# A change to a kernel

A Trainium2 kernel in raw Bass. Each change is traced through the code before it is run; then its result is given, and at the end why.

## The kernel

This version passes the check below. Parts that the changes do not touch are left out, as marked.

~~~python
from contextlib import ExitStack
import numpy as np
import concourse.bass as bass
from concourse import mybir
F32 = mybir.dt.float32
BF16 = mybir.dt.bfloat16
I32 = mybir.dt.int32
U32 = mybir.dt.uint32
ALU = mybir.AluOpType
ACT = mybir.ActivationFunctionType
AX_X = mybir.AxisListType.X
P = 128
HEADS = 16
HD = 8
CLAMP = 10000.0
DECAY_RATE = 0.01 * 0.01
EPS = 1e-5
SCORE_LIMIT = 40.0
SUM_LIMIT = 1e16
NPART = 3
TERMS = NPART * NPART * HD
def shape_constants(S, D):
    pos = np.arange(S, dtype=np.float64) - S // 2
    rows = np.stack([np.exp(-DECAY_RATE * pos), np.exp(DECAY_RATE * pos)]).astype(np.float32)
    j, i = np.arange(P)[:, None].astype(np.float64), np.arange(P)[None, :].astype(np.float64)
    diag = np.exp(-2 * DECAY_RATE * np.maximum(j - i, 0.0))
    head_sum = np.zeros((P, 32))
    head_sum[np.arange(D), 2 * (np.arange(D) // (2 * HD)) + np.arange(D) % 2] = 1.0
    lane = np.tile(np.arange(8, dtype=np.float64), (P, 4))
    pack = np.concatenate([np.eye(P), diag, head_sum, lane, np.ones((P, 1))], axis=1).astype(np.float32)
    c = np.arange(2 * S - P, dtype=np.float64)[None, :]
    band = np.exp(-DECAY_RATE * np.abs(c - j - (S - P))).astype(np.float32)
    return rows, pack, band
def block_kernel(nc, x, Wq, Wk, Wv, Wo, Wd, Wuk, Wuv, Wr, fc1, fc2, gate_w, up_w, down_w,
                 decay_rows, const_pack, decay_band, out):
    B, S, D = x.shape
    L = Wd.shape[1]
    E, _, F2 = fc1.shape
    F = F2 // 2
    NT = S // P
    HALF = S // 2
    CT = HALF // P
    PAIRS = B * HEADS // 2
    PPB = HEADS // 2
    NCH = B * 2
    NE = E + gate_w.shape[1] // F
    SCALE = float(np.float32(1.0) / (np.sqrt(np.float32(D)) + np.float32(1e-8)))
    NORM_LIMIT = (SCORE_LIMIT / SCALE) ** 2
# ... lines 49 to 52 left out
    parts_dram = nc.dram_tensor("parts_dram", (2, NPART, B * P, 2 * S), BF16, kind="Internal").ap()
    raw_dram = nc.dram_tensor("raw_dram", (2, B * P, S), F32, kind="Internal").ap()
    with ExitStack() as ctx:
        def sb(name, shape, dt=F32):
            return ctx.enter_context(nc.sbuf_tensor(name, shape, dt))
        def sem(name):
            return ctx.enter_context(nc.semaphore(name))
# ... lines 60 to 62 left out
        qT = sb("qT", [P, B * S])
        kT = sb("kT", [P, B * S])
        qkT = (qT, kT)
# ... lines 66 to 68 left out
        probs = sb("probs", [P, 6, S])
        stage = sb("stage", [P, 2, NPART, 2 * S], BF16)
        ptmp = sb("ptmp", [P, 2, S])
        rows_sb = sb("rows_sb", [P, 2, S])
# ... lines 73 to 91 left out
        Wr_sb = sb("Wr_sb", [P, E])
        late = stage[:, :, :, :].rearrange("p k a s -> p (k a s)").bitcast(F32)
        up_sb = late[:, 0:NE * 2 * F].rearrange("p (e n) -> p e n", e=NE)
        dn_sb = late[:, NE * 2 * F:NE * (2 * F + D)].rearrange("p (e n) -> p e n", e=NE)
# ... lines 96 to 100 left out
        ones = cpk[:, 2 * P + 64:2 * P + 65]
        x_tok = probs[:, 0:B, :]
        gflat = stacks[:, :].bitcast(F32)
        g_qk = gflat[0:HD, 0:4 * S].rearrange("d (k h s) -> d k h s", k=2, h=2)
        g_band = gflat[:, 4 * S:4 * S + 2 * S - P]
        g_q = gflat[0:HD, 6 * S:6 * S + P]
        g_scores, g_probs, g_pT = probs[:, 0, :], probs[:, 1, :], probs[:, 2, :]
        g_stat = test[:, 4:8]
        NB = HALF
        ev = [gflat[:, n * NB:(n + 1) * NB] for n in range(22)]
        x_res = [ptmp[:, 0, q * NB:(q + 1) * NB] for q in range(2)]
        a_chunk = [ptmp[:, 1, q * NB:(q + 1) * NB] for q in range(2)]
        y_pre, xn, xnT, aT = ((ev[16 + n], ev[n]) for n in range(4))
        outb, silu, part_e, acc = (ev[4 + 2 * n:6 + 2 * n] for n in range(4))
        hid = ev[12:15]
        ps = ctx.enter_context(nc.psum_tensor("ps", [P, 8, HALF], F32))
# ... lines 117 to 119 left out
        s_x = [sem(f"x_loaded{b}") for b in range(B)]
        wq_turned = sem("wq_turned")
        wkv_added, fold_done, fold_copied = sem("wkv_added"), sem("fold_done"), sem("fold_copied")
        xT_ready, xT_copied = sem("xT_ready"), sem("xT_copied")
        qk_ready, qk_kept = sem("qk_ready"), sem("qk_kept")
        v_ready, v_kept, v_squared = sem("v_ready"), sem("v_kept"), sem("v_squared")
        norm_ready, norm_maxed = sem("norm_ready"), sem("norm_maxed")
        prep_chain, stage_stored = sem("prep_chain"), sem("stage_stored")
        stage_ready = [sem("stage_ready_q"), sem("stage_ready_k")]
        test_ready, test_summed, flag_ready = sem("test_ready"), sem("test_summed"), sem("flag_ready")
        pad_zeroed, pads_zeroed = sem("pad_zeroed_by_dve"), sem("pads_zeroed_by_pool")
        pool_chain = sem("pool_chain")
        pool_stored = [sem("pool_stored_q"), sem("pool_stored_k")]
        pairs_stored = sem("pairs_stored")
        stack_loaded = [sem(f"stack_loaded{u}") for u in range(3)]
        scores_ready, diag_done = sem("scores_ready"), sem("diag_done")
        score_slots_free, prob_slots_free, exp_done = sem("score_slots_free"), sem("prob_slots_free"), sem("exp_done")
        v_copied, o_evacuated, o_turned, rec_done, o_kept = (sem(n) for n in ("v_copied", "o_evacuated", "o_turned", "rec_done", "o_kept"))
        g_raw, g_loaded, g_band_in, g_dve, g_pe, g_act = (sem(n) for n in ("g_raw", "g_loaded", "g_band_in", "g_dve", "g_pe", "g_act"))
# ... lines 139 to 143 left out
        c_var, c_rstd, c_xn, c_xnT, c_xnTk, c_lg = (sem(n) for n in ("var_done", "rstd_done", "xn_done", "xn_turned", "xn_kept", "logits_ready"))
        c_gap, c_exp, c_w = sem("gap_done"), sem("gap_exp"), sem("route_done")
        e_up, e_silu, e_hid, e_dn, e_part, e_acc = (sem(n) for n in ("up_ready", "silu_done", "hidden_done", "down_ready", "part_done", "acc_done"))
        c_shared, c_var2, c_rstd2, c_out = sem("shared_done"), sem("var2_done"), sem("rstd2_done"), sem("out_done")
        c_store = [sem("stored0"), sem("stored1")]
        block = ctx.enter_context(nc.Block())
        BODY_PAIRS = 3
        TPP = 2 * NT
        TPB = BODY_PAIRS * TPP
        ROUNDS = (PAIRS - 2) // BODY_PAIRS
        TAIL = ROUNDS * BODY_PAIRS
        FREE0 = 3
        LOADS = 2 * NPART * 16
        TILES = PAIRS * TPP
        G_LINKS = 9
        def apart(eng):
            eng.sem_inc(apart_ticks, 1)
        class Chain:
            def __init__(self, eng, s, per_call):
                self.eng, self.s, self.per_call = eng, s, per_call
            def start(self, call, offset=0):
                self.base, self.k = call * self.per_call + offset, 0
            def link(self, ins, wait=True):
                self.k += 1
                ins.then_inc(self.s, 1)
                if wait:
                    self.eng.wait_ge(self.s, self.base + self.k)
            def end(self):
                assert self.k == self.per_call, self.k
        at = [0]
        def small_tile(n, *dims):
            at[0] += n
            v = small[:, at[0] - n:at[0]]
            return v.rearrange("p (c k) -> p c k", c=CT) if dims else v
        stats = small_tile(CT * 6, 1)
        mv = small_tile(CT * 2, 1)
        stats2 = small_tile(CT * 6, 1)
        mv2 = small_tile(CT * 2, 1)
        var, rstd, var2, rstd2, gap, gexp, mhalf, ebase, w1, w2 = (small_tile(CT) for _ in range(10))
        logits, top8, idx_f, eq1, eq2 = (small_tile(CT * 8, 1) for _ in range(5))
        top_i = small_tile(CT * 8, 1).bitcast(U32)
        weights = [small_tile(CT * 8, 1) for _ in range(2)]
        @block.sync
        def _(sp):
# ... lines 188 to 193 left out
            sp.dma_start(Wq_sb[:, :], Wq).then_inc(s_wq, 16)
            for b in range(B):
                sp.dma_start(x_tok[:, b, :].rearrange("p (t d) -> p t d", t=NT), x_tiles[b]).then_inc(s_x[b], 16)
            for v in range(2):
                sp.dma_start(rows_sb[:, v, :], decay_rows[v:v + 1, :].to_broadcast([P, S])).then_inc(s_rows, 16)
            sp.dma_start(Wo_sb[:, :], Wo).then_inc(s_late_first, 16)
            sp.dma_start(Wr_sb[:, :], Wr).then_inc(s_late_first, 16)
            for v in range(2):
                for n in range(2):
                    sp.wait_ge(stage_ready[n], v + 1)
                    sp.dma_start(parts_dram[n, :, 0:P, v * S:(v + 1) * S].rearrange("a r s -> r a s"),
                                 stage[:, n, :, v * S:(v + 1) * S]).then_inc(stage_stored, 16)
            def load_pair(p, u):
                here = bass.ds(p * 2 * HD, 2 * HD)
                for a in range(NPART):
                    rows = slice(a * NPART * HD, (a + 1) * NPART * HD)
                    q_part = parts_dram[0, a:a + 1, here, :].rearrange("a (d h) s -> a d (h s)", h=2)
                    k_parts = parts_dram[1, :, here, :].rearrange("b (d h) s -> b d (h s)", h=2)
                    for n, src in ((0, q_part.to_broadcast([NPART, HD, 4 * S])), (1, k_parts)):
                        dst = sv[rows, u, n, :, :, :].rearrange("r h v s -> r (h v s)")
                        sp.dma_start(dst, src).then_inc(stack_loaded[u], 16)
            sp.wait_ge(stage_stored, 64)
            sp.wait_ge(pad_zeroed, 1)
# ... lines 217 to 233 left out
            with sp.Else():
# ... lines 235 to 238 left out
                for n in range(2):
                    sp.dma_start(raw_dram[n].rearrange("(b r) s -> r b s", b=B),
                                 qkT[n][:, :].rearrange("r (b s) -> r b s", b=B)).then_inc(g_raw, 16)
                sp.wait_ge(g_raw, 32)
                with sp.Fori(0, PAIRS) as p:
# ... lines 244 to 253 left out
            def chunk_io(c, q, first):
                if not first:
                    sp.wait_ge(c_y, c - 1)
                sp.dma_start(x_res[q].rearrange("p (t d) -> p t d", t=CT),
                             x_rows[bass.ds(c * HALF, HALF), :].rearrange("(t p) d -> p t d", p=P)).then_inc(c_x[q], 16)
            def chunk_store(c, q):
                sp.wait_ge(c_out, c + 1)
                sp.dma_start(out_rows[bass.ds(c * HALF, HALF), :].rearrange("(t p) d -> p t d", p=P),
                             outb[q].rearrange("p (t d) -> p t d", t=CT)).then_inc(c_store[q], 16)
            for q in range(2):
                sp.sem_inc(c_store[q], 16)
            chunk_io(0, 0, True)
            chunk_io(1, 1, True)
            with sp.Fori(0, NCH // 2 - 1) as i:
                for q in range(2):
                    chunk_io(i * 2 + (q + 2), q, False)
                    chunk_store(i * 2 + q, q)
            for q in range(2):
                chunk_store(NCH - 2 + q, q)
            for q in range(2):
                sp.wait_ge(c_store[q], 16 * NCH // 2 + 16)
        @block.gpsimd
        def _(pool):
            def split(src, n, v, k0):
                tab = rows_sb[:, v ^ n, :]
                hi, mid, lo = (stage[:, n, a, v * S:(v + 1) * S] for a in range(NPART))
                f, r = ptmp[:, 0, :], ptmp[:, 1, :]
                nc.gpsimd.tensor_tensor(f, src, tab, ALU.mult).then_inc(pool_chain, 1)
                nc.gpsimd.tensor_tensor(hi, src, tab, ALU.mult).then_inc(pool_chain, 1)
                pool.wait_ge(pool_chain, k0 + 2)
                nc.gpsimd.tensor_tensor(r, f, hi, ALU.subtract).then_inc(pool_chain, 1)
                nc.gpsimd.tensor_tensor(mid, f, hi, ALU.subtract).then_inc(pool_chain, 1)
                pool.wait_ge(pool_chain, k0 + 4)
                nc.gpsimd.tensor_tensor(lo, r, mid, ALU.subtract).then_inc(pool_chain, 1)
                pool.wait_ge(pool_chain, k0 + 5)
            for u in range(1, 3):
                nc.gpsimd.memset(sv[64:P, u].rearrange("r k h v s -> r (k h v s)").bitcast(F32), 0.0).then_inc(pads_zeroed, 1)
                pool.wait_ge(pads_zeroed, u)
            pool.wait_ge(s_wq, 16)
            for h in range(2):
                nc.gpsimd.tensor_copy(Wq_turned[:, :].rearrange("p (g d h) -> p h g d", g=PPB, h=2)[:, h],
                                      Wq_sb[:, :].rearrange("p (g h d) -> p h g d", g=PPB, h=2)[:, h]).then_inc(wq_turned, 1)
            pool.wait_ge(s_rows, 32)
            pool.wait_ge(qk_kept, 4)
            for v in range(2):
                split(kT[:, 0:S], 1, v, v * 5)
                pool.sem_inc(stage_ready[1], 1)
            pool.wait_ge(flag_ready, 1)
            fits = pool.value_load(flag[0:1, 0:1], min_val=0, max_val=P)
            with pool.If(fits >= P):
                pool.wait_ge(stage_stored, 64)
                pool.sem_inc(pairs_stored, PPB)
                with pool.Fori(1, B) as b:
                    for n in range(2):
                        for v in range(2):
                            split(qkT[n][:, bass.ds(b * S, S)], n, v, b * 20 + (n * 10 + v * 5 - 10))
                            apart(pool)
                        pool.dma_start(parts_dram[n, :, bass.ds(b * P, P), :].rearrange("a r s -> r a s"),
                                       stage[:, n, :, :]).then_inc(pool_stored[n], 16)
                    for n in range(2):
                        pool.wait_ge(pool_stored[n], b * 16)
                    pool.sem_inc(pairs_stored, PPB)
                pool.wait_ge(o_kept, PPB)
            with pool.Else():
                pool.wait_ge(attn_done, 1)
            nc.gpsimd.memset(mhalf, -0.5).then_inc(pool_const, 1)
            nc.gpsimd.memset(ebase, float(np.e)).then_inc(pool_const, 1)
            pool.wait_ge(pool_const, 2)
            def gather(c, b, q):
                if b is not None:
                    pool.wait_ge(c_xnTk, c)
                nc.gpsimd.tensor_copy(a_chunk[q].rearrange("t (o c h d) -> t o c h d", o=1, c=CT, h=HEADS),
                                      attn_chunk[:, bass.ds(0 if b is None else b, 1), q, :, :, :]).then_inc(c_a, 1)
            def ln_power(c):
                pool.wait_ge(c_var, c + 1)
                nc.gpsimd.tensor_tensor(rstd, var, mhalf, ALU.pow).then_inc(c_rstd, 1)
            def step(c, b, q, last, previous=True):
                if not last:
                    gather(c + 1, b + q, 1 - q)
                if previous:
                    finish(c - 1)
                pool.wait_ge(c_gap, c + 1)
                nc.gpsimd.tensor_tensor(gexp, ebase, gap, ALU.pow).then_inc(c_exp, 1)
                for e in range(E):
                    pool.wait_ge(e_part, c * E + (e + 1))
                    if e:
                        pool.wait_ge(e_acc, c * E + e)
                    nc.gpsimd.tensor_tensor(acc[q], xn[q] if e == 0 else acc[q], part_e[e % 2], ALU.add).then_inc(e_acc, 1)
                    if e == 3 and not last:
                        ln_power(c + 1)
            def finish(c):
                pool.wait_ge(c_var2, c + 1)
                nc.gpsimd.tensor_tensor(rstd2, var2, mhalf, ALU.pow).then_inc(c_rstd2, 1)
            gather(0, None, 0)
            ln_power(0)
            step(0, 0, 0, False, previous=False)
            with pool.Fori(0, NCH // 2 - 1) as i:
                step(i * 2 + 1, i, 1, False)
                step(i * 2 + 2, i + 1, 0, False)
            step(NCH - 1, NCH // 2 - 1, 1, True)
            finish(NCH - 1)
        @block.scalar
        def _(act):
            def turned(ap, order):
                return [ap.rearrange(f"p ({order}) -> p h g d", g=PPB, h=2)[:, h] for h in range(2)]
            k_weight = list(zip(turned(wfold[:, 2, :], "g d h"), turned(bank[4][:, 0:P], "g h d")))
            for done, copies in ((1, [(wfold[:, 0, :], bank[2][:, 0:P])]), (2, [(wfold[0:L, 1, :], bank[3][0:L, 0:P])]),
                                 (3, k_weight), (4, [(wfold[:, 3, :], bank[5][:, 0:P])])):
                act.wait_ge(fold_done, done)
                for dst, src in copies:
                    nc.scalar.activation(dst, src, ACT.Copy).then_inc(fold_copied, 1)
            for b in range(B):
                for h in range(2):
                    act.wait_ge(xT_ready, 2 * b + h + 1)
                    nc.scalar.activation(xT[:, b * S + h * HALF:b * S + (h + 1) * HALF], bank[h], ACT.Copy).then_inc(xT_copied, 1)
                for h in range(2):
                    if b:
                        act.wait_ge(norm_ready, 2 * b + h - 1)
                    for n in range(2):
                        act.wait_ge(qk_ready, 4 * b + 2 * h + n + 1)
                        src = bank[2 + 2 * h + n]
                        nc.scalar.activation(qkT[n][:, b * S + h * HALF:b * S + (h + 1) * HALF], src, ACT.Copy)
                        k = n * NCH + 2 * b + h
                        nc.scalar.activation(sq[:, h, n, :], src, ACT.Square, accum_out=sums[:, k:k + 1]).then_inc(qk_kept, 1)
                for h in range(2):
                    act.wait_ge(v_kept, 2 * b + h + 1)
                    if b or h:
                        act.wait_ge(v_squared, 2 * b + h)
                    k = 2 * NCH + 2 * b + h
                    nc.scalar.activation(sqv.rearrange("p (w t e) -> p w t e", w=PPB, t=CT),
                                         V_all[:, b * PPB:(b + 1) * PPB, CT * h:CT * (h + 1), :], ACT.Square,
                                         accum_out=sums[:, k:k + 1]).then_inc(v_squared, 1)
            def keep_a(c, q, src=bank[6]):
                act.wait_ge(c_aT, c + 1)
                nc.scalar.activation(aT[q], src, ACT.Copy).then_inc(c_aTk, 1)
            def keep_x(c, q, src=bank[6]):
                act.wait_ge(c_xnT, c + 1)
                nc.scalar.activation(xnT[q], src, ACT.Copy).then_inc(c_xnTk, 1)
            act.wait_ge(flag_ready, 1)
            fits = act.value_load(flag[0:1, 0:1], min_val=0, max_val=P)
            with act.If(fits >= P):
                with act.Fori(0, ROUNDS) as i:
                    for m in range(TPB):
                        if m % 2 == 0:
                            act.wait_ge(prob_slots_free, i * (TPB // 2) + (m // 2 + 1))
                        act.wait_ge(diag_done, i * TPB + (m + 1))
                        nc.scalar.activation(probs[:, m % 6, :], slot[m % 3], ACT.Exp, scale=SCALE).then_inc(score_slots_free, 1)
                for m in range(TAIL * TPP, TILES):
                    if m % 2 == 0:
                        act.wait_ge(prob_slots_free, m // 2 + 1)
                    act.wait_ge(diag_done, m + 1)
                    nc.scalar.activation(probs[:, m % 6, :], slot[m % 3], ACT.Exp, scale=SCALE).then_inc(score_slots_free, 1)
                    if m == TILES - TPP - 3:
                        keep_a(0, 0, bank[7])
                    if m == TILES - 3:
                        keep_x(0, 0, bank[7])
            with act.Else():
# ... lines 411 to 415 left out
                keep_x(0, 0, bank[7])
            def step(c, b, q, last):
                for e in range(NE):
                    act.wait_ge(e_up, c * NE + (e + 1))
                    nc.scalar.activation(silu[e % 2], bank[e % 2], ACT.Silu).then_inc(e_silu, 1)
                    if e == 2 and not last:
                        keep_a(c + 1, 1 - q)
                    if e == 8 and not last:
                        keep_x(c + 1, 1 - q)
            step(0, 0, 0, False)
            with act.Fori(0, NCH // 2 - 1) as i:
                step(i * 2 + 1, i, 1, False)
                step(i * 2 + 2, i + 1, 0, False)
            step(NCH - 1, NCH // 2 - 1, 1, True)
        @block.tensor
        def _(pe):
            mm = nc.tensor.matmul
            pe.wait_ge(s_pack, 16)
            pe.wait_ge(wkv_added, 1)
            nc.tensor.transpose(bank[2][:, 0:P], Wkv_sb[:, 2, :], ident).then_inc(fold_done, 1)
            pe.wait_ge(fold_copied, 1)
            mm(bank[3][0:L, 0:P], Wd_sb[:, :], wfold[:, 0, :], start=True, stop=True).then_inc(fold_done, 1)
            pe.wait_ge(fold_copied, 2)
            for n in range(2):
                mm(bank[4 + n][:, 0:P], wfold[0:L, 1, :], Wu_sb[:, n, :], start=True, stop=True).then_inc(fold_done, 1)
            pe.wait_ge(fold_copied, 5)
            pe.wait_ge(wq_turned, 2)
            for b in range(B):
                pe.wait_ge(s_x[b], 16)
                if b:
                    pe.wait_ge(xT_copied, 2 * b)
                for h in range(2):
                    for t in range(CT):
                        last = nc.tensor.transpose(bank[h][:, t * P:(t + 1) * P],
                                                   x_tok[:, b, (h * CT + t) * P:(h * CT + t + 1) * P], ident)
                    last.then_inc(xT_ready, 1)
                for h in range(2):
                    pe.wait_ge(xT_copied, 2 * b + h + 1)
                    if b:
                        pe.wait_ge(qk_kept, 4 * (b - 1) + 2 * h + 2)
                    rhs = xT[:, b * S + h * HALF:b * S + (h + 1) * HALF]
                    mm(bank[2 + 2 * h], Wq_turned[:, :], rhs, start=True, stop=True).then_inc(qk_ready, 1)
                    mm(bank[3 + 2 * h], wfold[:, 2, :], rhs, start=True, stop=True).then_inc(qk_ready, 1)
                for h in range(2):
                    if b or h:
                        pe.wait_ge(v_kept, 2 * b + h)
                    for t in range(CT):
                        k = b * S + (h * CT + t) * P
                        last = mm(bank[7][:, t * P:(t + 1) * P], xT[:, k:k + P], wfold[:, 3, :], start=True, stop=True)
                    last.then_inc(v_ready, 1)
                    pe.wait_ge(qk_kept, 4 * b + 2 * h + 2)
                    pe.wait_ge(norm_maxed, 2 * b + h + 1)
                    for n in range(2):
# ... lines 469 to 472 left out
            def turn_a(c, q, dst=bank[6]):
                pe.wait_ge(c_a, c + 1)
                for t in range(CT):
                    last = nc.tensor.transpose(dst[:, t * P:(t + 1) * P], a_chunk[q][:, t * P:(t + 1) * P], ident)
                last.then_inc(c_aT, 1)
            def project(c, q):
                pe.wait_ge(c_aTk, c + 1)
                for t in range(CT):
                    last = mm(bank[7][:, t * P:(t + 1) * P], aT[q][:, t * P:(t + 1) * P], Wo_sb[:, :], start=True, stop=True)
                last.then_inc(c_wo, 1)
            def turn_x(c, q, dst=bank[6]):
                pe.wait_ge(c_xn, c + 1)
                for t in range(CT):
                    last = nc.tensor.transpose(dst[:, t * P:(t + 1) * P], xn[q][:, t * P:(t + 1) * P], ident)
                last.then_inc(c_xnT, 1)
            pe.wait_ge(flag_ready, 1)
            fits = pe.value_load(flag[0:1, 0:1], min_val=0, max_val=P)
            with pe.If(fits >= P):
                def score_tile(i, m):
                    u, kt, h = (m // TPP) % BODY_PAIRS, (m % TPP) // 2, m % 2
                    if m % TPP == 0:
                        pe.wait_ge(stack_loaded[u], (i + m // TPB) * LOADS + LOADS)
                    pe.wait_ge(score_slots_free, i * TPB + (m + 1))
                    cuts = sorted({0, kt * P, HALF, S})
                    for lo, hi in zip(cuts, cuts[1:]):
                        v = 0 if lo >= kt * P else 1
                        last = mm(slot[m % 3][:, lo:hi], sv[:, u, 1, h, v, kt * P:(kt + 1) * P], sv[:, u, 0, h, v, lo:hi],
                                  start=True, stop=True)
                    last.then_inc(scores_ready, 1)
# ... lines 502 to 514 left out
                def turn_output(i, p):
                    pe.wait_ge(o_evacuated, i * BODY_PAIRS + (p + 1))
                    for c in range(CT):
                        last = nc.tensor.transpose(bank[7][:, c * P:(c + 1) * P], osb[:, c * P:(c + 1) * P], ident)
                    last.then_inc(o_turned, 1)
                LAST = (PAIRS - 1) * NT
                def chunk_0(g):
                    if g == LAST - 3:
                        pe.wait_ge(s_late_first, 2 * 16)
                        pe.wait_ge(o_kept, PAIRS - 2)
                        turn_a(0, 0, bank[7])
                    if g == LAST - 1:
                        project(0, 0)
                    if g == LAST:
                        pe.wait_ge(c_y, 1)
                    if g == LAST + 5:
                        pe.wait_ge(o_kept, PAIRS - 1)
                        turn_x(0, 0, bank[7])
                def group_step(i, g, tiles_left=True):
                    if tiles_left or 2 * g + 4 < TILES:
                        score_tile(i, 2 * g + 4)
                    if not tiles_left:
                        chunk_0(g)
                    if g % NT == 0 and g:
                        turn_output(i, g // NT - 1)
                    output_group(i, g)
                    if tiles_left or 2 * g + 5 < TILES:
                        score_tile(i, 2 * g + 5)
# ... lines 543 to 575 left out
            pe.wait_ge(s_late, 5 * 16)
            def route(c, q):
                pe.wait_ge(c_xnTk, c + 1)
                pe.wait_ge(c_y, c + 1)
                for t in range(CT):
                    last = mm(bank[7][:, t * E:(t + 1) * E], xnT[q][:, t * P:(t + 1) * P], Wr_sb[:, :], start=True, stop=True)
                last.then_inc(c_lg, 1)
            def up(c, q, e):
                pe.wait_ge(e_hid, c * NE + (e + 1))
                if e == 0:
                    pe.wait_ge(c_xnTk, c + 1)
                mm(bank[e % 2], up_sb[:, e, 0:F], xnT[q], start=True, stop=True)
                mm(bank[2 + e % 2], up_sb[:, e, F:2 * F], xnT[q], start=True, stop=True).then_inc(e_up, 1)
            def down(c, e):
                pe.wait_ge(e_hid, c * NE + (e + 3))
                if e == 0:
                    pe.wait_ge(c_shared, c + 1)
                elif e >= 2:
                    pe.wait_ge(e_part, c * E + (e - 1))
                for t in range(CT):
                    last = mm(bank[4 + e % 2][:, t * P:(t + 1) * P], hid[e % 3][:, t * P:(t + 1) * P], dn_sb[:, e, :], start=True, stop=True)
                last.then_inc(e_dn, 1)
            def down_shared(c):
                pe.wait_ge(e_hid, c * NE + (NE + 2))
                pe.wait_ge(e_part, c * E + (E - 1))
                for t in range(CT):
                    mm(bank[4][:, t * P:(t + 1) * P], hid[E % 3][:, t * P:(t + 1) * P], dn_sb[:, E, :], start=True, stop=False)
                    last = mm(bank[4][:, t * P:(t + 1) * P], hid[(E + 1) % 3][:, t * P:(t + 1) * P], dn_sb[:, E + 1, :], start=False, stop=True)
                last.then_inc(e_dn, 1)
            def step(c, b, q, last):
                up(c, q, 0)
                for e in range(1, NE):
                    up(c, q, e)
                    if not last and e == 3:
                        pe.wait_ge(c_lgk, c + 1)
                        project(c + 1, 1 - q)
                    if e < E:
                        down(c, e - 1)
                    if e == NE - 1:
                        down(c, E - 1)
                        if not last:
                            route(c + 1, 1 - q)
                    if not last:
                        if e == 1:
                            pe.wait_ge(c_xnTk, c + 1)
                            turn_a(c + 1, 1 - q)
                        if e == 7:
                            turn_x(c + 1, 1 - q)
                down_shared(c)
            pe.wait_ge(attn_done, 1)
            route(0, 0)
            step(0, 0, 0, False)
            with pe.Fori(0, NCH // 2 - 1) as i:
                step(i * 2 + 1, i, 1, False)
                step(i * 2 + 2, i + 1, 0, False)
            step(NCH - 1, NCH // 2 - 1, 1, True)
        @block.vector
        def _(dve):
            tt, ts = nc.vector.tensor_tensor, nc.vector.tensor_scalar
            dve.wait_ge(s_wkv, 80)
            tt(Wkv_sb[:, 2, :], Wkv_sb[:, 0, :], Wkv_sb[:, 1, :], ALU.add).then_inc(wkv_added, 1)
            for u in range(1):
                nc.vector.memzero(sv[64:P, u].rearrange("r k h v s -> r (k h v s)").bitcast(F32)).then_inc(pad_zeroed, 1)
# ... lines 639 to 645 left out
            def link(ins):
                links[0] += 1
                ins.then_inc(prep_chain, 1)
                dve.wait_ge(prep_chain, links[0])
            for b in range(B):
                for h in range(2):
                    dve.wait_ge(v_ready, 2 * b + h + 1)
                    nc.vector.tensor_copy(V_all[:, b * PPB:(b + 1) * PPB, CT * h:CT * (h + 1), :].rearrange("p w t e -> p t w e"),
                                          bank[7].rearrange("p (t w e) -> p t w e", t=CT, w=PPB)).then_inc(v_kept, 1)
                    dve.wait_ge(norm_ready, 2 * b + h + 1)
                    nc.vector.reduce_max(nmax[:, 2 * b + h:2 * b + h + 1], bank[6][0:64, :], AX_X).then_inc(norm_maxed, 1)
                if b < 2:
                    v = b
                    dve.wait_ge(qk_kept, 4)
                    dve.wait_ge(s_rows, 32)
                    hi, mid, lo = (stage[:, 0, a, v * S:(v + 1) * S] for a in range(NPART))
                    f, r = probs[:, 4, :], probs[:, 5, :]
                    link(tt(f, qT[:, 0:S], rows_sb[:, v, :], ALU.mult))
                    link(nc.vector.tensor_copy(hi, f))
                    link(tt(r, f, hi, ALU.subtract))
                    link(nc.vector.tensor_copy(mid, r))
                    link(tt(lo, r, mid, ALU.subtract))
                    dve.sem_inc(stage_ready[0], 1)
            dve.wait_ge(norm_maxed, 2 * B + 1)
            link(nc.vector.reduce_max(testv[0:64, 0:1], nmax[:, :], AX_X))
            link(nc.vector.tensor_copy(testv[0:32, 1:2], testv[32:64, 0:1]))
            link(tt(testv[0:32, 2:3], testv[0:32, 0:1], testv[0:32, 1:2], ALU.mult))
            link(ts(test[0:32, 0:1], testv[0:32, 2:3], NORM_LIMIT, None, ALU.is_le))
            dve.wait_ge(v_squared, 2 * B)
            dve.wait_ge(qk_kept, 4 * B)
            link(ts(testv[:, :], sums[:, :], SUM_LIMIT, None, ALU.is_le))
            link(nc.vector.tensor_reduce(test[:, 1:2], testv[:, :], AX_X, ALU.min))
            tt(test[:, 2:3], test[:, 0:1], test[:, 1:2], ALU.mult).then_inc(test_ready, 1)
            dve.wait_ge(test_summed, 1)
            nc.vector.tensor_copy(flag[0:1, 0:1], bank[0][0:1, 0:1]).then_inc(flag_ready, 1)
# ... lines 681 to 684 left out
            rt = Chain(dve, route_chain, 8)
            def statistics(chain, src, st, m, v, s):
                for t in range(CT):
                    last = nc.vector.bn_stats(st[:, t, :], src[:, t * P:(t + 1) * P])
                chain.link(last)
                apart(dve)
                for t in range(CT):
                    last = nc.vector.bn_aggr(m[:, t, :], st[:, t, :])
                chain.link(last)
                ts(v, m[:, :, 1], EPS, None, ALU.add).then_inc(s, 1)
            def normal_rows(dst, src, m, r):
                for t in range(CT):
                    last = ts(dst[:, t * P:(t + 1) * P], src[:, t * P:(t + 1) * P], m[:, t, 0:1], r[:, t:t + 1], ALU.subtract, ALU.mult)
                return last
            def ln1_statistics(c, i, q):
                ln.start(c)
                dve.wait_ge(c_x[q], i * 16 + 16)
                dve.wait_ge(c_wo, c + 1)
                tt(y_pre[q], bank[7], x_res[q], ALU.add).then_inc(c_y, 1)
                dve.wait_ge(c_y, c + 1)
                statistics(ln, y_pre[q], stats, mv, var, c_var)
            def ln1_rows(c, q):
                dve.wait_ge(c_rstd, c + 1)
                normal_rows(xn[q], y_pre[q], mv, rstd).then_inc(c_xn, 1)
            with dve.If(fits >= P):
                def copy_v(i, p):
                    nc.vector.tensor_copy(Vring[:, p % 3, :, :, 0:HD],
                                          V_all[:, bass.ds(i * BODY_PAIRS + p, 1), :, :].rearrange("r o t (h d) -> r (o t) h d", h=2)).then_inc(v_copied, 1)
                def fix_diagonal(i, m):
                    kt = (m % TPP) // 2
                    dve.wait_ge(scores_ready, i * TPB + (m + 1))
                    d = slot[m % 3][:, kt * P:(kt + 1) * P]
                    tt(d, d, diag_fix, ALU.mult).then_inc(diag_done, 1)
                def evacuate(i, p):
                    dve.wait_ge(prob_slots_free, (i * BODY_PAIRS + (p + 1)) * NT + FREE0)
                    nc.vector.tensor_copy(osb[:, :], bank[6]).then_inc(o_evacuated, 1)
                def normalise(i, p):
                    dve.wait_ge(o_turned, i * BODY_PAIRS + (p + 1))
                    o = bank[7].rearrange("t (c g r) -> t g c r", c=CT, g=4)
                    rv = rec[:, :].rearrange("t (g c) -> t g c", g=4)
                    nc.vector.reciprocal(rv, o[:, :, :, HD]).then_inc(rec_done, 1)
                    dve.wait_ge(rec_done, i * BODY_PAIRS + (p + 1))
                    tt(attn_pair[:, bass.ds(i * BODY_PAIRS + p, 1), :, :, :].rearrange("t o g c d -> t (o g c) d"),
                       o[:, :, :, 0:HD].rearrange("t g c d -> t g c d"),
                       rv.unsqueeze(3).to_broadcast([P, 4, CT, HD]), ALU.mult).then_inc(o_kept, 1)
                def tile_step(i, m, final=False):
                    r, p = m % TPP, m // TPP
                    if r == 3:
                        evacuate(i, p - 1)
                    fix_diagonal(i, m)
                    if r == 6:
                        normalise(i, p - 1)
                    if r == 10 and not (final and p == PAIRS - 1):
                        copy_v(i, p + 1)
# ... lines 739 to 756 left out
            with dve.Else():
# ... lines 758 to 760 left out
                with dve.Fori(0, PAIRS) as p:
                    dve.wait_ge(g_loaded, p * 32 + 32)
                    apart(dve)
                    for h in range(2):
                        with dve.Fori(0, NT) as t:
# ... lines 766 to 780 left out
                            chain.end()
                dve.sem_inc(attn_done, 1)
                ln1_statistics(0, 0, 0)
                ln1_rows(0, 0)
            def route(c, q):
                rt.start(c)
                dve.wait_ge(c_lg, c + 1)
                nc.vector.tensor_copy(logits, bank[7][:, 0:CT * E].rearrange("t (c e) -> t c e", c=CT)).then_inc(c_lgk, 1)
                dve.wait_ge(c_lgk, c + 1)
                apart(dve)
                for t in range(CT):
                    last = nc.vector.max(top8[:, t, :], logits[:, t, :])
                rt.link(last)
                tt(gap, top8[:, :, 1], top8[:, :, 0], ALU.subtract).then_inc(c_gap, 1)
                for t in range(CT):
                    last = nc.vector.max_index(top_i[:, t, :], top8[:, t, :], logits[:, t, :])
                rt.link(last)
                rt.link(nc.vector.tensor_copy(idx_f, top_i))
                lanes = lane8.rearrange("t (c e) -> t c e", c=CT)
                tt(eq1, lanes, idx_f[:, :, 0:1].to_broadcast([P, CT, E]), ALU.is_equal)
                tt(eq2, lanes, idx_f[:, :, 1:2].to_broadcast([P, CT, E]), ALU.is_equal)
                dve.wait_ge(c_exp, c + 1)
                rt.link(ts(w2, gexp, 1.0, None, ALU.add))
                rt.link(nc.vector.reciprocal(w1, w2))
                rt.link(tt(w2, gexp, w1, ALU.mult))
                tt(eq1, eq1, w1.unsqueeze(2).to_broadcast([P, CT, E]), ALU.mult)
                rt.link(tt(eq2, eq2, w2.unsqueeze(2).to_broadcast([P, CT, E]), ALU.mult))
                rt.link(tt(weights[q], eq1, eq2, ALU.add))
                rt.end()
            def hidden(c, e):
                dve.wait_ge(e_silu, c * NE + (e + 1))
                tt(hid[e % 3], silu[e % 2], bank[2 + e % 2], ALU.mult).then_inc(e_hid, 1)
            def weigh(c, q, e):
                dve.wait_ge(e_dn, c * (E + 1) + (e + 1))
                if e >= 2:
                    dve.wait_ge(e_acc, c * E + (e - 1))
                tt(part_e[e % 2].rearrange("t (c d) -> t c d", c=CT), bank[4 + e % 2].rearrange("t (c d) -> t c d", c=CT),
                   weights[q][:, :, e:e + 1].to_broadcast([P, CT, P]), ALU.mult).then_inc(e_part, 1)
            def step(c, i, q, last, previous=True):
                for e in range(NE):
                    hidden(c, e)
                    if e == 1 and previous:
                        ln2_statistics(c - 1, 1 - q)
                    if e == 2:
                        route(c, q)
                        weigh(c, q, 0)
                    if 2 <= e <= E - 1:
                        weigh(c, q, e - 1)
                    if e == 3 and previous:
                        ln2_rows(c - 1, 1 - q)
                    if e == 4 and not last:
                        ln1_statistics(c + 1, i + q, 1 - q)
                    if e == 5 and not last:
                        ln1_rows(c + 1, 1 - q)
                weigh(c, q, E - 1)
                dve.wait_ge(e_dn, c * (E + 1) + (E + 1))
                dve.wait_ge(e_acc, c * E + E)
                dve.wait_ge(c_store[q], i * 16 + 16)
                tt(outb[q], bank[4], acc[q], ALU.add).then_inc(c_shared, 1)
            def ln2_statistics(c, q):
                ln2.start(c)
                dve.wait_ge(c_shared, c + 2)
                statistics(ln2, outb[q], stats2, mv2, var2, c_var2)
            def ln2_rows(c, q):
                dve.wait_ge(c_rstd2, c + 1)
                normal_rows(outb[q], outb[q], mv2, rstd2).then_inc(c_out, 1)
            dve.sem_inc(c_shared, 1)
            dve.sem_inc(e_hid, 2)
            step(0, 0, 0, False, previous=False)
            with dve.Fori(0, NCH // 2 - 1) as i:
                step(i * 2 + 1, i, 1, False)
                step(i * 2 + 2, i + 1, 0, False)
            step(NCH - 1, NCH // 2 - 1, 1, True)
            ln2_statistics(NCH - 1, 1)
            ln2_rows(NCH - 1, 1)
_INS = ["L0_attn_x", "L0_attn_Wq", "L0_attn_Wk", "L0_attn_Wv", "L0_attn_Wo", "L0_attn_W_down_kv", "L0_attn_W_up_k",
        "L0_attn_W_up_v", "L0_ffn_w_router", "L0_ffn_fc1_w", "L0_ffn_fc2_w", "L0_ffn_gate_w", "L0_ffn_up_w", "L0_ffn_down_w"]
def kernel(**inputs):
    import concourse.bacc as _bacc
    from concourse.bass_utils import run_bass_kernel_spmd as _run
    nc = _bacc.Bacc("TRN2", target_bir_lowering=False, num_devices=1)
    shape = inputs["L0_attn_x"].shape
    consts = dict(zip(("decay_rows", "const_pack", "decay_band"), shape_constants(shape[1], shape[2])))
    arrays, args = {}, []
    for name, a in [(n, inputs[n]) for n in _INS] + list(consts.items()):
        a = np.ascontiguousarray(a)
        arrays[f"in_{name}"] = a
        args.append(nc.dram_tensor(f"in_{name}", a.shape, mybir.dt.from_np(a.dtype), kind="ExternalInput").ap())
    out = nc.dram_tensor("out_0", shape, F32, kind="ExternalOutput").ap()
# ... lines 870 to 873 left out
~~~

## The check

Each version is built for the chip and then run in the instruction-level simulator with its race detector on. The run must end, and the outputs must be finite and agree with the reference within bounds. A version can fail by a data race, a semaphore race, a deadlock, NaN or inf, wrong values, a read of memory that it has not written, or a refusal by the build. The simulator fills memory that was never written with NaN and refuses most reads of bytes that still belong to an earlier tile.

## Change 1, to the kernel above

~~~diff
--- before.py
+++ after.py
@@ -126,6 +126,7 @@
         norm_ready, norm_maxed = sem("norm_ready"), sem("norm_maxed")
         prep_chain, stage_stored = sem("prep_chain"), sem("stage_stored")
         stage_ready = [sem("stage_ready_q"), sem("stage_ready_k")]
+        stage_k_half = sem("stage_ready_k_half")
         test_ready, test_summed, flag_ready = sem("test_ready"), sem("test_summed"), sem("flag_ready")
         pad_zeroed, pads_zeroed = sem("pad_zeroed_by_dve"), sem("pads_zeroed_by_pool")
         pool_chain = sem("pool_chain")
@@ -201,6 +202,8 @@
             for v in range(2):
                 for n in range(2):
                     sp.wait_ge(stage_ready[n], v + 1)
+                    if n and v:
+                        sp.wait_ge(stage_k_half, 1)
                     sp.dma_start(parts_dram[n, :, 0:P, v * S:(v + 1) * S].rearrange("a r s -> r a s"),
                                  stage[:, n, :, v * S:(v + 1) * S]).then_inc(stage_stored, 16)
             def load_pair(p, u):
@@ -274,10 +277,10 @@
                 sp.wait_ge(c_store[q], 16 * NCH // 2 + 16)
         @block.gpsimd
         def _(pool):
-            def split(src, n, v, k0):
-                tab = rows_sb[:, v ^ n, :]
-                hi, mid, lo = (stage[:, n, a, v * S:(v + 1) * S] for a in range(NPART))
-                f, r = ptmp[:, 0, :], ptmp[:, 1, :]
+            def split(src, n, v, k0, tokens=S):
+                tab = rows_sb[:, v ^ n, 0:tokens]
+                hi, mid, lo = (stage[:, n, a, v * S:v * S + tokens] for a in range(NPART))
+                f, r = ptmp[:, 0, 0:tokens], ptmp[:, 1, 0:tokens]
                 nc.gpsimd.tensor_tensor(f, src, tab, ALU.mult).then_inc(pool_chain, 1)
                 nc.gpsimd.tensor_tensor(hi, src, tab, ALU.mult).then_inc(pool_chain, 1)
                 pool.wait_ge(pool_chain, k0 + 2)
@@ -295,8 +298,8 @@
                                       Wq_sb[:, :].rearrange("p (g h d) -> p h g d", g=PPB, h=2)[:, h]).then_inc(wq_turned, 1)
             pool.wait_ge(s_rows, 32)
             pool.wait_ge(qk_kept, 4)
-            for v in range(2):
-                split(kT[:, 0:S], 1, v, v * 5)
+            for v, tokens in ((0, S), (1, HALF)):
+                split(kT[:, 0:tokens], 1, v, v * 5, tokens)
                 pool.sem_inc(stage_ready[1], 1)
             pool.wait_ge(flag_ready, 1)
             fits = pool.value_load(flag[0:1, 0:1], min_val=0, max_val=P)
@@ -327,14 +330,17 @@
             def ln_power(c):
                 pool.wait_ge(c_var, c + 1)
                 nc.gpsimd.tensor_tensor(rstd, var, mhalf, ALU.pow).then_inc(c_rstd, 1)
+            def gap_power(c):
+                pool.wait_ge(c_gap, c + 1)
+                nc.gpsimd.tensor_tensor(gexp, ebase, gap, ALU.pow).then_inc(c_exp, 1)
             def step(c, b, q, last, previous=True):
                 if not last:
                     gather(c + 1, b + q, 1 - q)
                 if previous:
                     finish(c - 1)
-                pool.wait_ge(c_gap, c + 1)
-                nc.gpsimd.tensor_tensor(gexp, ebase, gap, ALU.pow).then_inc(c_exp, 1)
                 for e in range(E):
+                    if e == E - 1 and not last:
+                        gap_power(c + 1)
                     pool.wait_ge(e_part, c * E + (e + 1))
                     if e:
                         pool.wait_ge(e_acc, c * E + e)
@@ -346,6 +352,7 @@
                 nc.gpsimd.tensor_tensor(rstd2, var2, mhalf, ALU.pow).then_inc(c_rstd2, 1)
             gather(0, None, 0)
             ln_power(0)
+            gap_power(0)
             step(0, 0, 0, False, previous=False)
             with pool.Fori(0, NCH // 2 - 1) as i:
                 step(i * 2 + 1, i, 1, False)
@@ -362,10 +369,12 @@
                 act.wait_ge(fold_done, done)
                 for dst, src in copies:
                     nc.scalar.activation(dst, src, ACT.Copy).then_inc(fold_copied, 1)
-            for b in range(B):
+            def keep_xT(b):
                 for h in range(2):
                     act.wait_ge(xT_ready, 2 * b + h + 1)
                     nc.scalar.activation(xT[:, b * S + h * HALF:b * S + (h + 1) * HALF], bank[h], ACT.Copy).then_inc(xT_copied, 1)
+            keep_xT(0)
+            for b in range(B):
                 for h in range(2):
                     if b:
                         act.wait_ge(norm_ready, 2 * b + h - 1)
@@ -375,6 +384,8 @@
                         nc.scalar.activation(qkT[n][:, b * S + h * HALF:b * S + (h + 1) * HALF], src, ACT.Copy)
                         k = n * NCH + 2 * b + h
                         nc.scalar.activation(sq[:, h, n, :], src, ACT.Square, accum_out=sums[:, k:k + 1]).then_inc(qk_kept, 1)
+                if b < B - 1:
+                    keep_xT(b + 1)
                 for h in range(2):
                     act.wait_ge(v_kept, 2 * b + h + 1)
                     if b or h:
@@ -440,15 +451,15 @@
                 mm(bank[4 + n][:, 0:P], wfold[0:L, 1, :], Wu_sb[:, n, :], start=True, stop=True).then_inc(fold_done, 1)
             pe.wait_ge(fold_copied, 5)
             pe.wait_ge(wq_turned, 2)
-            for b in range(B):
+            def turn_batch(b):
                 pe.wait_ge(s_x[b], 16)
-                if b:
-                    pe.wait_ge(xT_copied, 2 * b)
                 for h in range(2):
                     for t in range(CT):
                         last = nc.tensor.transpose(bank[h][:, t * P:(t + 1) * P],
                                                    x_tok[:, b, (h * CT + t) * P:(h * CT + t + 1) * P], ident)
                     last.then_inc(xT_ready, 1)
+            turn_batch(0)
+            for b in range(B):
                 for h in range(2):
                     pe.wait_ge(xT_copied, 2 * b + h + 1)
                     if b:
@@ -456,6 +467,8 @@
                     rhs = xT[:, b * S + h * HALF:b * S + (h + 1) * HALF]
                     mm(bank[2 + 2 * h], Wq_turned[:, :], rhs, start=True, stop=True).then_inc(qk_ready, 1)
                     mm(bank[3 + 2 * h], wfold[:, 2, :], rhs, start=True, stop=True).then_inc(qk_ready, 1)
+                if b < B - 1:
+                    turn_batch(b + 1)
                 for h in range(2):
                     if b or h:
                         pe.wait_ge(v_kept, 2 * b + h)
@@ -602,10 +615,12 @@
                     mm(bank[4][:, t * P:(t + 1) * P], hid[E % 3][:, t * P:(t + 1) * P], dn_sb[:, E, :], start=True, stop=False)
                     last = mm(bank[4][:, t * P:(t + 1) * P], hid[(E + 1) % 3][:, t * P:(t + 1) * P], dn_sb[:, E + 1, :], start=False, stop=True)
                 last.then_inc(e_dn, 1)
-            def step(c, b, q, last):
-                up(c, q, 0)
+            def step(c, b, q, last, started=0):
+                if not started:
+                    up(c, q, 0)
                 for e in range(1, NE):
-                    up(c, q, e)
+                    if e >= started:
+                        up(c, q, e)
                     if not last and e == 3:
                         pe.wait_ge(c_lgk, c + 1)
                         project(c + 1, 1 - q)
@@ -622,9 +637,11 @@
                         if e == 7:
                             turn_x(c + 1, 1 - q)
                 down_shared(c)
+            up(0, 0, 0)
+            up(0, 0, 1)
             pe.wait_ge(attn_done, 1)
             route(0, 0)
-            step(0, 0, 0, False)
+            step(0, 0, 0, False, started=2)
             with pe.Fori(0, NCH // 2 - 1) as i:
                 step(i * 2 + 1, i, 1, False)
                 step(i * 2 + 2, i + 1, 0, False)
@@ -654,18 +671,18 @@
                                           bank[7].rearrange("p (t w e) -> p t w e", t=CT, w=PPB)).then_inc(v_kept, 1)
                     dve.wait_ge(norm_ready, 2 * b + h + 1)
                     nc.vector.reduce_max(nmax[:, 2 * b + h:2 * b + h + 1], bank[6][0:64, :], AX_X).then_inc(norm_maxed, 1)
-                if b < 2:
-                    v = b
+                if b < 3:
+                    n, v, t0 = ((0, 0, 0), (0, 1, 0), (1, 1, HALF))[b]
                     dve.wait_ge(qk_kept, 4)
                     dve.wait_ge(s_rows, 32)
-                    hi, mid, lo = (stage[:, 0, a, v * S:(v + 1) * S] for a in range(NPART))
-                    f, r = probs[:, 4, :], probs[:, 5, :]
-                    link(tt(f, qT[:, 0:S], rows_sb[:, v, :], ALU.mult))
+                    hi, mid, lo = (stage[:, n, a, v * S + t0:(v + 1) * S] for a in range(NPART))
+                    f, r = probs[:, 4, t0:S], probs[:, 5, t0:S]
+                    link(tt(f, qkT[n][:, t0:S], rows_sb[:, v ^ n, t0:S], ALU.mult))
                     link(nc.vector.tensor_copy(hi, f))
                     link(tt(r, f, hi, ALU.subtract))
                     link(nc.vector.tensor_copy(mid, r))
                     link(tt(lo, r, mid, ALU.subtract))
-                    dve.sem_inc(stage_ready[0], 1)
+                    dve.sem_inc(stage_k_half if n else stage_ready[0], 1)
             dve.wait_ge(norm_maxed, 2 * B + 1)
             link(nc.vector.reduce_max(testv[0:64, 0:1], nmax[:, :], AX_X))
             link(nc.vector.tensor_copy(testv[0:32, 1:2], testv[32:64, 0:1]))
@@ -821,10 +838,7 @@
                     hidden(c, e)
                     if e == 1 and previous:
                         ln2_statistics(c - 1, 1 - q)
-                    if e == 2:
-                        route(c, q)
-                        weigh(c, q, 0)
-                    if 2 <= e <= E - 1:
+                    if 1 <= e <= E - 1:
                         weigh(c, q, e - 1)
                     if e == 3 and previous:
                         ln2_rows(c - 1, 1 - q)
@@ -833,6 +847,8 @@
                     if e == 5 and not last:
                         ln1_rows(c + 1, 1 - q)
                 weigh(c, q, E - 1)
+                if not last:
+                    route(c + 1, 1 - q)
                 dve.wait_ge(e_dn, c * (E + 1) + (E + 1))
                 dve.wait_ge(e_acc, c * E + E)
                 dve.wait_ge(c_store[q], i * 16 + 16)
@@ -846,6 +862,7 @@
                 normal_rows(outb[q], outb[q], mv2, rstd2).then_inc(c_out, 1)
             dve.sem_inc(c_shared, 1)
             dve.sem_inc(e_hid, 2)
+            route(0, 0)
             step(0, 0, 0, False, previous=False)
             with dve.Fori(0, NCH // 2 - 1) as i:
                 step(i * 2 + 1, i, 1, False)
~~~

### Trace

1. Hunks in order.
- New semaphore `stage_k_half`; SP waits on it before the K store of v=1.
- Pool `split` gains `tokens`; for v=1 it covers columns 0:HALF of kT.
- Pool `gap_power` leaves the head of `step`; it is called for chunk 0 up front and for c+1 before the e=E-1 addition. Touches gap, gexp, c_gap, c_exp.
- ACT `keep_xT(b+1)` moves ahead of the V squares (banks 0, 1, xT, xT_copied).
- PE `turn_batch(b+1)` moves ahead of the V matmuls; the wait `xT_copied, 2*b` is removed.
- PE issues `up(0,0,0)` and `up(0,0,1)` before `attn_done`; `step(0)` takes started=2.
- DVE prepares three parts instead of two; the third is K, v=1, HALF:S.
- DVE `weigh(0)` moves to e=1; `route(c+1)` moves to the end of step c, and `route(0,0)` comes first.

2. Sizes. A bank holds HALF fp32. Eight banks of 2 KiB give HALF=512, S=1024, CT=4, NT=8. x_tok takes probs slots 0..B-1 while DVE scratch takes 4 and 5, so B is at most 4. The third part needs B at least 3, or `stage_k_half` would never rise. The host shape is not printed. B=4 fits the layout: PAIRS=32, ROUNDS=10, TILES=512, NCH=8. The steps below take it, with E=8 and NE=10, which match `e == 8` and the 8-wide top-8.

3. K staging. Do the halves meet? Pool writes `stage[:, n, a, v * S:v * S + tokens]`, columns 1024..1535. DVE writes `v * S + t0:(v + 1) * S`, columns 1536..2047. They are disjoint and together full. The table is `v ^ n` = 0 on both engines. DVE reads kT columns 512..1023 after `qk_kept` 4, which covers both halves of batch 0. Each of its five operations passes through `link`, which waits for completion, so the following `sem_inc` reports finished data. SP waits for `stage_ready[1]` 2 and `stage_k_half` 1, and each has one incrementing engine. Pool makes five increments per split, so 10 before the loop; the loop base at b=1, n=0, v=0 is 20-10=10. DVE operands are SBUF tensors starting at partition 0, bf16 output to SBUF, legal. Scratch probs 4 and 5 are outside x_tok, and ACT's exps come only after `flag_ready`. Pool rewrites stage only after `stage_stored` 64, which includes the store that waited for DVE's half.

4. The removed `xT_copied` wait. Can `turn_batch(b+1)` overwrite banks 0 and 1 while ACT reads them? Before it, the qk loop of b waits `xT_copied` 2b+1 and 2b+2. At b=0 that is 2, both copies of batch 0; at b=2 it is 6. So the banks are free. V writes bank 7, qk writes 2..5. The norm target is in left-out lines, though DVE reads its result from bank 6. x_tok[b+1] is guarded by `s_x[b]` inside the helper.

5. Does the early turning form a cycle? ACT in batch 0 copies qk (qk_kept 4), then keep_xT(1) needs xT_ready 3 and 4. PE issues those right after qk of batch 0, needing only x. PE's V loop needs DVE's v_kept and norm_maxed, and qk_kept 2 and 4, already given. ACT then squares V. In batch 1 ACT waits norm_ready 1 and 2, which PE's V loop of batch 0 provides. PE's qk of batch 1 waits xT_copied 3 and 4, already made. At b=3 neither side calls the helper: four calls each. xT columns are distinct per batch.

6. Early `up`. Which accesses to banks 0..3 could still be open? `slot` is not printed; presumably slots are bank pairs. ACT's `keep_x` comes at m=509, so `c_xnTk` 1 alone does not cover exps 510 and 511, which use slots 0 and 1. This is the sharp place. PE has by then issued output group 255, which multiplies probs of those two tiles; `output_group` is left out, but consuming probs requires an exp wait there. Moreover `up` waits `e_hid` 1 and 2, supplied by `dve.sem_inc(e_hid, 2)` after DVE's whole attention branch. The final `normalise` waits `o_turned`, which follows the last PE output. Thus both exps precede it. DVE's last diagonal fix was awaited by ACT through `diag_done`.

7. DVE's `sem_inc` is sequencer-only and by itself does not wait for its last multiply out of bank 7. The two ups write banks 0..3 only, and `route(0,0)`, which writes bank 7, still follows `attn_done`. The incrementer of `attn_done` on the fast branch is left out. Weights: `s_late` 80 is waited before either up. xnT[0] is ev[18], finished by `c_xnTk` 1.

8. ACT may now write silu[0]=ev[6] before PE's wait for `attn_done`. `e_up` comes from a PE matmul after all score matmuls, and the Trainium skill's TensorE page says matmuls complete in program order, so the reads are over. On the fallback branch DVE's increment follows all of its chain and ACT's `keep_x` follows its own loop.

9. Does chunk 0 start? DVE raises e_hid to 2, then route waits `c_lg` 1. PE runs up 0 and up 1, then route. DVE raises c_lgk and c_gap; Pool, having done gather(0) and ln_power(0), runs gap_power(0) and raises c_exp; DVE finishes route. Nothing here needs gather(1). ACT's silus can proceed beside this. With started=2, e=1 skips only the up; down(0,0) and turn_a remain.

10. weigh(0) at e=1. It needs e_dn 9c+1. PE's down(c,0) follows up(c,1), whose e_hid 10c+2 is already met, and needs e_hid 10c+3 from hidden(c,0) and c_shared c+1. No circle. turn_a comes after down. For c>=1 DVE runs ln2_statistics first, letting Pool's finish go before Pool waits e_part. part_e[0] reuse is covered by `e_acc, c * E + E` at the previous step's end. hid reuse: hidden(3) follows weigh(0), hidden(4) follows weigh(1), hidden(9) follows weigh(6). Each closes its down read.

11. End of a step, middle c=3. DVE has made all hiddens (e_hid 42) and weigh(7), which needs e_acc 30 (Pool through e=5) and e_dn 35. Pool adds e=6, then waits c_gap 5. PE after down(3,7) reaches route(4), needing c_xnTk 5 (ACT after silu 8) and c_y 5 (DVE at e=4). turn_x at e=7 rests on rstd from Pool's e=3. Route is issued before down_shared, so c_lg 5 comes; DVE raises c_gap 5, Pool gives c_exp 5 and then adds e=7. DVE then waits e_dn 36 and e_acc 32. down_shared needs e_hid 42 and e_part 31, both earlier. No cycle.

12. Route state. Calls are 0, then 1, then 2..7 in the loop for i=0..2; the last step makes none: eight calls. The chain has 8 links per call, base 8c, in sequence. route(c+1) writes weights[1-q]; weigh reads weights[q]. Its final link waits for completion before the next step. Pool reads gap before c_exp, for which DVE waits before any later gap write. gexp is rewritten only after c_gap c+2, following the linked readers. PE's project(c+1) overwrites bank 7 after c_lgk c+1, when the logits were copied.

13. Forecast: no failure follows from the printed lines. The riskiest access is the early `up` into banks 0..3 and the silu write behind it. They are closed by `pe.wait_ge(e_hid, c * NE + (e + 1))`, whose increment stands after DVE's final normalise, with PE order. Remaining doubt lies in left-out aliases and the unseen shape. A pass is expected.

Verdict before the run: it passes the check (chance of passing: 86 in 100).

### Result

The version passed the check.

## Why change 1 passed

A near version failed with a semaphore race:

~~~text
SemaphoreRace: DVE (I-2962) increments semaphore 126:stage_ready_k from 2 to 3 and is not ordered after SP (I-70)'s wait for it >= 1, which can be met by Pool (I-351) (incremented it to 1) and also by this update: on hardware the wait may pass after either.
~~~

From that version to this one:

~~~diff
--- before.py
+++ after.py
@@ -127,4 +127,5 @@
         prep_chain, stage_stored = sem("prep_chain"), sem("stage_stored")
         stage_ready = [sem("stage_ready_q"), sem("stage_ready_k")]
+        stage_k_half = sem("stage_ready_k_half")
         test_ready, test_summed, flag_ready = sem("test_ready"), sem("test_summed"), sem("flag_ready")
         pad_zeroed, pads_zeroed = sem("pad_zeroed_by_dve"), sem("pads_zeroed_by_pool")
@@ -201,5 +202,7 @@
             for v in range(2):
                 for n in range(2):
-                    sp.wait_ge(stage_ready[n], v + 1 + (n * v))
+                    sp.wait_ge(stage_ready[n], v + 1)
+                    if n and v:
+                        sp.wait_ge(stage_k_half, 1)
                     sp.dma_start(parts_dram[n, :, 0:P, v * S:(v + 1) * S].rearrange("a r s -> r a s"),
                                  stage[:, n, :, v * S:(v + 1) * S]).then_inc(stage_stored, 16)
@@ -680,5 +683,5 @@
                     link(nc.vector.tensor_copy(mid, r))
                     link(tt(lo, r, mid, ALU.subtract))
-                    dve.sem_inc(stage_ready[n], 1)
+                    dve.sem_inc(stage_k_half if n else stage_ready[0], 1)
             dve.wait_ge(norm_maxed, 2 * B + 1)
             link(nc.vector.reduce_max(testv[0:64, 0:1], nmax[:, :], AX_X))
~~~

The place most easily broken is the hand-over of K's second staged copy. Pool now writes columns 1024..1535 of `stage[:, 1]` and DVE writes 1536..2047 (HALF is 512). SP may store the copy only when both halves are complete.

SP waits for Pool with `sp.wait_ge(stage_ready[n], v + 1)`, and for DVE with `if n and v:` `sp.wait_ge(stage_k_half, 1)`. DVE signals through `dve.sem_inc(stage_k_half if n else stage_ready[0], 1)`. Each of the three semaphores therefore has one incrementing engine. DVE's increment stands behind five `link` calls, each of which waits for its instruction to complete.

The near version let DVE raise `stage_ready[n]` with n=1, and SP waited for `v + 1 + (n * v)`, which is 1 and then 3. The final 3 needs all three increments, but the earlier wait for 1 does not say whose increment meets it. The message states this: Pool took `stage_ready_k` to 1, DVE's update from 2 to 3 is not ordered after SP's wait for >= 1, and the wait may pass after either. Passing on DVE's increment would allow the v=0 store before Pool had finished its split.

The deciding rule is this: an increment that a `wait_ge` did not count but that could also meet it must be ordered after that wait or after the increments that the wait counted. DVE's increment is ordered after neither.

On a chip. No chip run of this version is shown, and a pass in the simulator leaves that open.

The trace in hindsight. Step 3 decided it: the halves are disjoint and "each has one incrementing engine", which is exactly what separates this version from the near one. Its numbers recount correctly: four stores give 64, and Pool's loop base at b=1 is 20-10=10.

Step 6 rested on a guess about `slot` and on the left-out `output_group`; step 7 rested on an unseen `attn_done` increment. Steps 2, 6 and 11 used a shape inferred from the layout. The pass shows no fault in these places under the check. It does not print those lines, and the fallback branch discussed in step 8 is not shown to have run.

To carry over. When part of a buffer's preparation moves to a second engine, check every wait on the shared semaphore, including the lower ones, for an increment from the new engine that could meet it. A sufficient final count does not protect an earlier wait.
